# A change to a kernel

A Trainium2 kernel in raw Bass. Each change is traced through the code before it is run; then its result is given, and at the end why.

## The kernel

This version passes the check below. Parts that the changes do not touch are left out, as marked.

~~~python
import concourse.bass as bass
from concourse import mybir
from contextlib import ExitStack
class Steps:
    def __init__(self, sem, names):
        self.sem, self.names = sem, names.split()
    def at(self, round_, name=None):
        n = len(self.names) if name is None else self.names.index(name) + 1
        return round_ * len(self.names) + n
def mixed_layer(nc, x, ctx_in, decay, bonus, gate_w, gate_b, ew1, eb1, ew2, eb2, sw1, sb1, sw2, sb2, out):
    f32, f32r, bf16 = mybir.dt.float32, mybir.dt.float32r, mybir.dt.bfloat16
    i32, u32 = mybir.dt.int32, mybir.dt.uint32
    ALU, ACT, AX = mybir.AluOpType, mybir.ActivationFunctionType, mybir.AxisListType
    P = 128
    B, T, D = x.shape
    E, _, HR = ew1.shape
    S_EXP, _, HS = sw1.shape
    GB = 4
    NQ = B // GB
    TT = 32
    TB = T // TT
    NT = NQ * TB
    QT = GB * T
    NTOK = B * T
    KC = D // P
    CB = D // 32
    CW = CB + KC
    CPS = HS // P
    CH = S_EXP * CPS
    NCH = NQ * CH
# ... lines 31 to 37 left out
    RING = 3
# ... lines 39 to 45 left out
    TH = T // 2
    TS = TH + 1
# ... lines 48 to 56 left out
    xn_dram = nc.dram_tensor("xn_rows", (NTOK, D), f32, kind="Internal").ap()
    table_dram = nc.dram_tensor("slot_table", (TROWS * P, 1), i32, kind="Internal").ap()
    y_dram = nc.dram_tensor("expert_rows", (SLOT_TILES * P, D), f32, kind="Internal").ap()
    keep_dram = nc.dram_tensor("rows_kept", (2, P, TB * D), f32, kind="Internal").ap()
# ... lines 61 to 63 left out
    top = ExitStack()
    with top:
        def sb(name, shape, dt=f32, where=top):
            return where.enter_context(nc.sbuf_tensor(name, shape, dt))
        def sem(name):
            return top.enter_context(nc.semaphore(name))
        token_mem = ExitStack()
        xs = sb("xs", [P, 2, 2, KC, QT], f32r, token_mem)
        xhi, xlo = xs[:, :, 0], xs[:, :, 1]
        X2 = sb("X2", [P, NQ, TB, D], where=token_mem)
        token_mem.close()
        early_mem = ExitStack()
        xf = sb("xf", [P, KC, HQ], where=early_mem)
        pw_a = sb("pw_a", [P, 3, 2, D], where=early_mem)
        sb("tokens_and_first_rows", [P, 2 * KC * QT + 2 * TB * D], where=early_mem)
        pw_b = sb("pw_b", [P, 4, 2, D], where=early_mem)
        early_mem.close()
        EH = E // 2
        last_tokens = 2 * KC * QT
        raw_mem = ExitStack()
        sb("tokens_kept_raw", [P, last_tokens], where=raw_mem)
        e2raw = sb("e2raw", [P, E, D], where=raw_mem)
        raw_mem.close()
        low_mem = ExitStack()
        sb("tokens_kept", [P, last_tokens], where=low_mem)
        e2lo = sb("e2lo", [P, E, D], f32r, low_mem)
        low_mem.close()
        sb("tokens_and_rows", [P, 2 * last_tokens + NQ * TB * D])
        first_mem = ExitStack()
        sb("early_rows", [P, RING, QT], where=first_mem)
        grow0 = sb("grow0", [P, KC, T], where=first_mem)
        boost0 = sb("boost0", [P, KC, T], where=first_mem)
        keep1 = sb("keep1", [P, CB, T1], where=first_mem)
        vp2 = sb("vp2", [P, 2, CB, TT], where=first_mem)
        sb("low_rows", [P, 2 * RING * QT - 2 * KC * T - CB * T1 - 2 * D], where=first_mem)
        pw_c = sb("pw_c", [P, 2, RING, D], where=first_mem)
        first_mem.close()
        ring_mem = ExitStack()
        hf = sb("hf", [P, RING, QT], where=ring_mem)
        hhi = sb("hhi", [P, RING, QT], f32r, ring_mem)
        hlo = sb("hlo", [P, RING, QT], f32r, ring_mem)
        w2hi = sb("w2hi", [P, RING, D], f32r, ring_mem)
        w2lo = sb("w2lo", [P, RING, D], f32r, ring_mem)
        w2_raw = sb("w2_raw", [P, RING, D], where=ring_mem)
        w1hi = sb("w1hi", [P, RING, KC, P], f32r, ring_mem)
        w1lo = sb("w1lo", [P, RING, KC, P], f32r, ring_mem)
        w1_raw = sb("w1_raw", [P, RING, KC, P], where=ring_mem)
        ring_mem.close()
        routed_mem = ExitStack()
        xgT = sb("xgT", [P, 2, KC, P], where=routed_mem)
        e1 = sb("e1", [P, 3, KC, P], where=routed_mem)
        xg_more = sb("xg_more", [P, 4, D], where=routed_mem)
        sb("shared_rows", [P, KC * P], where=routed_mem)
        rf = sb("rf", [P, RB, P], where=routed_mem)
        rhi = sb("rhi", [P, RB, P], f32r, routed_mem)
        ysb = sb("ysb", [P, YB, D], where=routed_mem)
        rlo = sb("rlo", [P, 2, P], f32r, routed_mem)
        routed_mem.close()
        sb("rings", [P, 9 * RING * D])
        ident = sb("ident", [P, P])
# ... lines 124 to 133 left out
        wu = sb("wu", [2 * CW, GB, 32])
        wuT = sb("wuT", [P, 2 * CW])
        w_neg = sb("w_neg", [P, CW])
        w_pos = sb("w_pos", [P, CW])
        w_down = sb("w_down", [P, CW])
        uw = sb("uw", [P, CW])
        cap_uw = sb("cap_uw", [P, CW])
        cap = sb("cap", [P, 1])
        shift = sb("shift", [P, 1])
        carry = sb("carry", [P, 2])
# ... lines 144 to 153 stand in the diff
        st6 = sb("st6", [P, TB, 6])
        mv = sb("mv", [P, TB, 2])
        veps = sb("veps", [P, TB])
        rstd = sb("rstd", [P, TB])
        logits = sb("logits", [P, TB, E])
        gates = sb("gates", [P, TB, E])
        gmax = sb("gmax", [P, TB])
        gsum = sb("gsum", [P, TB])
        grec = sb("grec", [P, TB])
        gt = sb("gt", [P, E])
# ... lines 164 to 187 left out
        zero_mem = ExitStack()
        zero_i = sb("zero_i", [P, (TROWS * P) // P], i32, zero_mem)
        zero_mem.close()
        bias_s = sb("bias_s", [P, D])
        wkv_mem = ExitStack()
        kn = sb("kn", [P, TB, D], where=wkv_mem)
        vin = sb("vin", [P, TB, D], where=wkv_mem)
        grow = sb("grow", [P, CB, T], where=wkv_mem)
        boost = sb("boost", [P, CB, T], where=wkv_mem)
        keep = sb("keep", [P, CB, TS], where=wkv_mem)
        ek = sb("ek", [P, CB, TH], where=wkv_mem)
        vp = sb("vp", [P, CB, TH], where=wkv_mem)
        es = sb("es", [P, CB, TS], where=wkv_mem)
        ev = sb("ev", [P, CB, TS], where=wkv_mem)
        qq = sb("qq", [P, CB, TS], where=wkv_mem)
        pp = sb("pp", [P, CB, TS], where=wkv_mem)
        den = sb("den", [P, CB, TH], where=wkv_mem)
        num = sb("num", [P, CB, TH], where=wkv_mem)
# ... lines 206 to 211 stand in the diff
        weights_mem.close()
        yg = sb("yg", [P, NQ, 2, TB, D])
        rvT = sb("rvT", [1, P], i32)
        NS = SLOT_TILES + 8
        xrow = sb("xrow", [P, NS], i32)
        bslot = sb("bslot", [P, NS])
        slot_mem = ExitStack()
        cmp = sb("cmp", [P, E, TPE], where=slot_mem)
        rv = sb("rv", [P, P], where=slot_mem)
        ohT = sb("ohT", [64, P], where=slot_mem)
# ... lines 222 to 225 left out
        slot_mem.close()
        xg = sb("xg", [P, 4, D])
# ... lines 228 to 230 left out
        acc = [top.enter_context(nc.psum_tensor(f"acc{i}", [P, D], f32)) for i in range(TB)]
        up = [top.enter_context(nc.psum_tensor(f"up{i}", [P, QT], f32)) for i in range(RING)]
        misc = top.enter_context(nc.psum_tensor("misc", [P, 512], f32))
        RANK0 = 256
        t_bank = [misc, up[0]]
# ... lines 236 to 239 left out
        def part(buf, i):
            return flat(buf[:])[:, D * (i % 2):D * (i % 2) + D].rearrange("p (c t) -> p c t", t=TT)
        def state(buf):
            return flat(buf[:])[:, 0:CB * T1].rearrange("p (c t) -> p c t", t=T1)
# ... lines 244 to 260 left out
        x_bank = [misc, misc, acc[2], misc]
# ... lines 262 to 283 left out
        xT_ps, gate_ps, lg_ps, rank_ps = sem("xT_ps"), sem("gate_ps"), sem("lg_ps"), sem("rank_ps")
        b1_ps, cnt_ps, rv_ps, ids_ps, bs_ps = sem("b1_ps"), sem("cnt_ps"), sem("rv_ps"), sem("ids_ps"), sem("bs_ps")
        b1_ok = sem("b1_ok")
        ln1 = Steps(sem("ln1"), "s0 s1 s2 s3 a0 a1 a2 a3 veps n0 n1 n2 n3")
        early1 = Steps(sem("early1"), "s a veps")
        kn_ok = sem("kn_ok")
        early2 = Steps(sem("early2"), "s a veps")
        tab = Steps(sem("tab"), "wu neg pos down uw cap")
        boost_arg = sem("boost_arg")
        tabs0 = Steps(sem("tabs0"), "keep grow boost")
        rec0 = Steps(sem("rec0"), "ln rec")
        tabs = Steps(sem("tabs"), "grow relu boost keep")
        wt = Steps(sem("wt"), "tk tv")
        wkv0 = Steps(sem("wkv0"), "es cq sq h hv den ev cp sp num nt nr y")
        wkv = Steps(sem("wkv"), "es h ev hv cq sq den cp sp num nt nr y ty")
# ... lines 299 to 304 stand in the diff
        pcon = Steps(sem("pcon"), "ramp id0 tri0 id tri ie eb thr ip tok stage z")
        cph = Steps(sem("cph"), "cnt cmp nt tend fin etile move es ctiles ts trow0 rve eq trow oh tri mul shift row")
        tvec = Steps(sem("tvec"), "rvT ohT idf xrow bs")
        pst, cz = sem("pst"), sem("cz")
        rT, rup, ry = sem("rT"), sem("rup"), sem("ry")
        r2hi, r2lo = sem("r2hi"), sem("r2lo")
        r1, rxc, rhh, rff, rhl, rye = sem("r1"), sem("rxc"), sem("rhh"), sem("rff"), sem("rhl"), sem("rye")
        yst = [sem(f"yst{i}") for i in range(YB)]
        comb1, comb2s = sem("comb1"), sem("comb2s")
        block = top.enter_context(nc.Block())
# ... lines 315 to 319 left out
        def chunk_of(c):
            i = c % CH
# ... lines 322 to 334 left out
        def tokens(c):
            return slice(HQ, QT) if late_half(c) else slice(0, QT)
        def last_schedule(step, head, tile, late, final, extra):
            c0 = CH * (NQ - 1)
# ... lines 339 to 354 left out
        e2_order = [e for k in range(CH) for e in e2_at(k)]
        def schedule(q, step, head, half, mid, tile, late=None, final=None, extra=lambda k: None):
            eng = step.engine
            c0 = CH * q
# ... lines 359 to 386 left out
            assert at == c0 + CH
# ... lines 388 to 399 left out
        def _(sp):
# ... lines 401 to 422 left out
            def load_tiles(tiles):
                rows = slice(tiles[0], tiles[-1] + 1)
                for g in range(GB):
                    sp.dma_start(X2[32 * g:32 * g + 32, 0, rows], xq[0, g, :, rows]).then_inc(x_tile[tiles[0]], 16)
            def load_values(tiles):
                rows = slice(tiles[0], tiles[-1] + 1)
                for g in range(GB):
                    sp.dma_start(vin[32 * g:32 * g + 32, rows], vq[0, g, :, rows]).then_inc(v_tile[tiles[0]], 16)
            def load_pre(p):
                sp.dma_start(early_w1(p).rearrange("p (k h) -> p k h", k=KC),
# ... lines 433 to 438 left out
            sp.dma_start(gw_f[:], gate_w.rearrange("(k p) e -> p k e", p=P)).then_inc(c_in, 16)
            sp.dma_start(gb_b[:], gate_b.rearrange("(o e) -> o e", o=1).broadcast_to([P, E])).then_inc(c_in, 16)
            sp.dma_start(b1_rows[:], sb1.rearrange("s (n h) -> (s n) h", h=P)).then_inc(c_in, 16)
# ... lines 442 to 445 left out
            for e, row in ((0, bias_s[:]), (1, bias_g[:, 0])):
                sp.dma_start(row, sb2[e:e + 1].broadcast_to([P, D])).then_inc(s_in, 16)
# ... lines 448 to 451 left out
            for c in range(CH):
# ... lines 453 to 455 left out
                if c == CH // 4:
                    load_rows(2)
                if c == CH - 6:
                    load_ctx(2)
            for q in range(1, NQ):
                last = q == NQ - 1
                c0 = CH * q
                chunks = HOLD - c0 if last else CH
# ... lines 464 to 466 left out
                if last:
# ... lines 468 to 470 left out
                    sp.wait_ge(gate_ps, NQ - 1)
# ... lines 472 to 474 left out
                rounds = 1 + E // 4 if last else (chunks - 3) // 3
# ... lines 476 to 480 left out
                if last:
# ... lines 482 to 496 left out
                for n in range(3 * rounds, chunks):
                    load_w2(c0 + n, c0 + n, n)
                    load_w1(c0 + n + 3, c0 + n + 3, (n + 3) % CH)
            for c in (HOLD, HOLD + 1):
                load_w2(c, c, c % CH)
# ... lines 502 to 504 left out
            for c in range(HOLD, NCH):
                if c >= HOLD + 2:
                    load_w2(c, c, c % CH)
                if c + 3 < NCH:
                    load_w1(c + 3, c + 3, (c + 3) % CH)
# ... lines 510 to 525 left out
        def _(pe):
# ... lines 527 to 530 left out
            def up_product(c, static, q):
# ... lines 532 to 537 left out
                for k in range(KC):
                    last = splits(up[slot][:, tok], (w1hi[:, slot, k], w1lo[:, slot, k]),
                                  (xhi[:, par, k, tok], xlo[:, par, k, tok]), k == 0, k == KC - 1)
                last.then_inc(up_done, 1)
# ... lines 542 to 544 left out
            def routed_T(s):
# ... lines 546 to 548 left out
                for k in range(KC):
                    last = nc.tensor.transpose(t_bank[i][:, P * k:P * k + P], gathered(s)[:, P * k:P * k + P],
                                               ident[:])
                last.then_inc(rT, 1)
# ... lines 553 to 558 left out
            class step:
                engine = pe
                def __new__(cls, c, static=None):
                    static = c if static is None else static
                    q, n = static // CH, static % CH
                    slot = static % RING
                    ahead = static + 2
                    new_block = isinstance(c, int) and ahead % CH == 0 and ahead < NCH
                    more = not isinstance(c, int) or ahead < HOLD or c >= HOLD and ahead < NCH
                    if more and not new_block:
                        up_product(c + 2, ahead, ahead // CH)
# ... lines 570 to 585 left out
                    ends = isinstance(c, int) and n == CH - 1
                    for t in tiles:
                        last = nc.tensor.matmul(acc[t][:], hlo[:, slot, P * t:P * t + P], w2hi[:, slot],
                                                start=False,
                                                stop=ends or isinstance(c, int) and c == HOLD - 1
                                                and acc[t] in y_bank)
                    last.then_inc(down_done, 1)
                    if new_block:
                        block_ready(ahead // CH)
                        up_product(c + 2, ahead, ahead // CH)
            def transpose_x(t, rows, bank):
                pe.wait_ge(norm, t + 1)
                for k in range(KC):
# ... lines 599 to 604 stand in the diff
                    nc.tensor.matmul(misc[:], gw2[:, k], xhi[:, (q + 1) % 2, k], start=k == 0, stop=False)
                    last = nc.tensor.matmul(misc[:], gw2[:, k], xlo[:, (q + 1) % 2, k], start=False, stop=k == KC - 1)
# ... lines 607 to 615 stand in the diff
                nc.tensor.matmul(misc[:, RANK0:RANK0 + E], tri[:], member[:], start=True, stop=False)
                nc.tensor.matmul(misc[:, RANK0:RANK0 + E], ones_bf[:], msum[:], start=False, stop=True)\
                    .then_inc(rank_ps, 1)
            pe.wait_ge(pcon.sem, pcon.at(0, "id"))
            def key_T(i):
                pe.wait_ge(kn_ok, i + 1)
                if i == 2:
                    pe.wait_ge(x2_ok, 1)
                if i == 3:
                    pe.wait_ge(v_ok, TB)
                for k in range(KC):
                    last = nc.tensor.transpose(key_bank[i][:, P * k:P * k + P], kn[:, i, P * k:P * k + P], ident[:])
                last.then_inc(kT_ps, 1)
            def value_T(i):
                pe.wait_ge(v_tile[min(i, 2)], 16 * GB)
                for k in range(KC):
                    last = nc.tensor.transpose(value_bank[i][:, P * k:P * k + P], vin[:, i, P * k:P * k + P], ident[:])
                last.then_inc(vT_ps, 1)
            def result_T(i):
# ... lines 635 to 639 left out
                rows = flat(den[:])[:, D * (i % 2):D * (i % 2) + D]
                for k in range(KC):
                    last = nc.tensor.transpose(result_bank[i][:, P * k:P * k + P], rows[:, P * k:P * k + P], ident[:])
                last.then_inc(yT_ps, 1)
            def early_x(i):
                if i == 0:
                    pe.wait_ge(b1_ok, 1)
# ... lines 647 to 652 left out
            nc.tensor.transpose(misc[:, 0:2 * CW], wu[:].rearrange("b g c -> b (g c)"),
                                ident[0:2 * CW, 0:2 * CW]).then_inc(uw_ps, 1)
# ... lines 655 to 662 left out
            nc.tensor.transpose(misc[:, 0:CH], b1_rows[:], ident[0:CH, 0:CH]).then_inc(b1_ps, 1)
            early_x(0)
            def pre_up_product(n):
# ... lines 666 to 670 left out
                for k in range(KC):
                    last = nc.tensor.matmul(up[n % RING][:, up_piece(n)], early_w1(p)[:, P * k:P * k + P], xf[:, k, P * i:P * i + P],
                                            start=k == 0, stop=k == KC - 1)
                last.then_inc(pre_up, 1)
# ... lines 675 to 700 left out
            for q in range(NQ):
                def head(j, q=q):
                    if j == 0:
                        gate_transpose(q)
                def tile(tb, j, q=q):
                    t = TB * q + tb
                    if j == 0 and q < NQ - 1:
                        pe.wait_ge(gsm.sem, gsm.at(q, "lg"))
                        if not isinstance(t, int) or t:
                            pe.wait_ge(rt.sem, rt.at(t - 1, "rank"))
                        transpose_x(t + TB, xt, misc)
                    if j == 1:
# ... lines 713 to 718 stand in the diff
                        routing_products(t)
                def late(j):
                    if j == 0:
                        pe.wait_ge(rt.sem, rt.at(NT - 1, "msum"))
                        nc.tensor.matmul(misc[:, 0:E], ones_bf[:], msum[:], start=True, stop=True)\
                            .then_inc(cnt_ps, 1)
                    if j == 2:
                        pe.wait_ge(cph.sem, cph.at(0))
                        nc.tensor.transpose(misc[:, 0:P], rv[:], ident[:]).then_inc(rv_ps, 1)
                def final(j):
                    if j == 0:
                        pe.wait_ge(tvec.sem, tvec.at(0, "idf"))
                        nc.tensor.transpose(misc[:, P:2 * P], ids_f[:], ident[:]).then_inc(ids_ps, 1)
                        nc.tensor.matmul(misc[:, 2 * P:3 * P], eb1_at[32:32 + E], ohT[32:32 + E], start=True,
# ... lines 733 to 737 left out
            def routed_up(s):
# ... lines 739 to 741 left out
                for k in range(KC):
                    last = nc.tensor.matmul(r_bank[s % 2][:, 0:P], e1[:, s % 3, k], xgT[:, s % 2, k],
                                            start=k == 0, stop=k == KC - 1)
                last.then_inc(rup, 1)
# ... lines 746 to 777 left out
            for t in range(TB):
                for c in (NCH - 2, NCH - 1):
# ... lines 780 to 782 left out
                    last = nc.tensor.matmul(acc[t][:], hlo[:, slot, tok], w2hi[:, slot], start=False,
                                            stop=c == NCH - 1)
                last.then_inc(tile_ready, 1)
        @block.scalar
        def _(act):
            def split_w1(c, static):
# ... lines 789 to 791 left out
                nc.scalar.copy(w1hi[:, slot], w1_raw[:, slot]).then_inc(w1_hi, 1)
            def split_w2(c, static):
                slot = static % RING
                act.wait_ge(w2_in[slot], 16 * uses(c, static))
                nc.scalar.copy(w2hi[:, slot], w2_raw[:, slot]).then_inc(w2_hi, 1)
            class step:
                engine = act
                def __new__(cls, c, static=None):
                    static = c if static is None else static
                    slot, n = static % RING, static % CH
                    cc = chunk_of(c) if isinstance(c, int) else c - CH * (static // CH)
                    bias, tok = b1_col[:, bass.ds(cc, 1)], tokens(c)
                    last = isinstance(c, int) and c == NCH - 1
                    if last:
                        act.wait_ge(down_done, c - 2)
                        split_w2(c, static)
                    act.wait_ge(b1_ok, 1)
                    act.wait_ge(up_done, c + 1)
                    need(act, down_done, c - 2)
                    nc.scalar.activation(hhi[:, slot, tok], up[slot][:, tok], ACT.Gelu, bias=bias).then_inc(h_hi, 1)
                    act.wait_ge(b1_ok, 1)
                    need(act, h_lo, c - 2)
                    nc.scalar.activation(hf[:, slot, tok], up[slot][:, tok], ACT.Gelu, bias=bias).then_inc(h_full, 1)
                    if not last:
# ... lines 816 to 818 left out
            def wkv_exp(r):
                act.wait_ge(wt.sem, wt.at(r - HT, "tk"))
                act.wait_ge(con.sem, con.at(0, "shift"))
                nc.scalar.activation(ek[:], ek[:], ACT.Exp, bias=shift[:]).then_inc(wexp.sem, 1)
# ... lines 823 to 829 left out
            def early_exp(i):
# ... lines 831 to 834 left out
                nc.scalar.activation(part(ek, i), key_bank[i][:].rearrange("p (c t) -> p c t", t=TT), ACT.Exp,
                                     bias=shift[:]).then_inc(ek_ok, 1)
            def early_values(i):
                act.wait_ge(vT_ps, i + 1)
                nc.scalar.copy(values(i), value_bank[i][:].rearrange("p (c t) -> p c t", t=TT)).then_inc(v_ok, 1)
# ... lines 840 to 844 left out
            def first_keep():
                act.wait_ge(tab.sem, tab.at(0, "neg"))
                nc.scalar.activation(keep1[:, :, 1:].rearrange("p (c g) t -> p c g t", g=GB),
                                     w_neg[:, CB:].unsqueeze(2).unsqueeze(3).broadcast_to([P, KC, GB, TT]), ACT.Exp)\
                    .then_inc(tabs0.sem, 1)
            def first_grow():
                act.wait_ge(tab.sem, tab.at(0, "down"))
                act.wait_ge(pcon.sem, pcon.at(0, "ramp"))
                for b in range(KC):
                    last = nc.scalar.activation(grow0[:, b], ramp[:], ACT.Exp, scale=w_down[:, CB + b:CB + b + 1])
                last.then_inc(tabs0.sem, 1)
# ... lines 856 to 859 left out
            def table_grow(b):
                ins = nc.scalar.activation(grow[:, b], ramp[:], ACT.Exp, scale=w_down[:, b:b + 1])
                if b == CB - 1:
                    ins.then_inc(tabs.sem, 1)
            def table_relu(b):
# ... lines 865 to 867 left out
                ins = nc.scalar.activation(boost[:, b, 1:], ramp[:, 1:], ACT.Relu, bias=cap_uw[:, b:b + 1],
                                           scale=w_pos[:, b:b + 1])
                if b == CB - 1:
                    ins.then_inc(tabs.sem, 1)
            def table_boost():
                act.wait_ge(tabs.sem, tabs.at(0, "relu"))
                nc.scalar.activation(boost[:], boost[:], ACT.Exp, bias=cap[:], scale=-1.0).then_inc(tabs.sem, 1)
            def table_keep():
                nc.scalar.activation(keep[:, :, 1:], w_neg[:, 0:CB].unsqueeze(2).broadcast_to([P, CB, TH]), ACT.Exp)\
                    .then_inc(tabs.sem, 1)
            def gate_exp(q):
                act.wait_ge(gsm.sem, gsm.at(q, "sub"))
                nc.scalar.activation(gates[:], gates[:], ACT.Exp).then_inc(gexp, 1)
            def x_hi(t, par, tb, bank):
                act.wait_ge(xT_ps, t + 1)
                nc.scalar.copy(xhi[:, par, :, bass.ds(P * tb, P)],
                               bank[:].rearrange("p (k n) -> p k n", k=KC)).then_inc(xhi_ok, 1)
            def split_e2(e):
                part = 0 if e < EH else 1 + (e - EH) // 2
                act.wait_ge(e2_in[part], 16 * (2 if part else EH))
                nc.scalar.copy(e2hi[:, e], e2raw[:, e]).then_inc(r2hi, 1)
            nc.scalar.preload_act_table_set("natural_log_exp_and_others")
            for at, vector in ((0, decay), (CW, bonus)):
                act.dma_start(wu[at + CB:at + CW], vector.rearrange("(b g p) -> b g p", g=GB, p=32)).then_inc(uw_in, 16)
                act.dma_start(wu[at:at + CB], vector.rearrange("(b o p) -> b o p", o=1, p=32)
                              .broadcast_to([CB, GB, 32])).then_inc(uw_in, 16)
# ... lines 894 to 896 left out
            def x_full(i):
                act.wait_ge(xT_ps, i + 1)
                nc.scalar.copy(xf[:, :, P * i:P * i + P],
                               x_bank[i][:].rearrange("p (k n) -> p k n", k=KC)).then_inc(xf_ok, 1)
            def x_hi_again(i):
                act.wait_ge(xf_ok, i + 1)
                tok = slice(P * i, P * i + P)
                nc.scalar.copy(xhi[:, 1, :, tok], xf[:, :, tok]).then_inc(xhi_ok, 1)
            def pre_gelu(n):
                p = n % PRE
                act.wait_ge(b1_ok, 1)
                act.wait_ge(pre_up, n + 1 + RING if n < RING else n + 1)
                need(act, pre_down, n - 5)
                nc.scalar.activation(hf[:, n % RING, piece(n)], up[n % RING][:, up_piece(n)], ACT.Gelu,
                                     bias=b1_col[:, p:p + 1]).then_inc(pre_h, 1)
# ... lines 912 to 917 left out
            for b in range(CB // 2 - 1):
                table_grow(b)
            early_reciprocal(0)
            for b in range(CB // 2 - 1, CB):
# ... lines 922 to 926 left out
            nc.scalar.copy(b1_col[:], misc[:, 0:CH]).then_inc(b1_ok, 1)
# ... lines 928 to 969 left out
            for q in range(NQ):
# ... lines 971 to 975 left out
                    if j == 1:
                        nc.scalar.preload_act_table_set("natural_log_exp_and_others")
                        wkv_exp(r)
                        if r == 2:
                            table_keep()
                    if j == 6:
                        nc.scalar.preload_act_table_set("natural_log_exp_and_others")
                        wkv_reciprocal(r)
                def tile(tb, j, q=q):
                    if j == 1 and q < NQ - 1:
# ... lines 986 to 991 stand in the diff
                schedule(q, step, head, half, lambda: None, tile, lambda j: None, extra=extra)
            act.wait_ge(tvec.sem, tvec.at(0))
            act.wait_ge(down_done, HOLD - 2)
            def routed_h(s):
                i, bank = s % RB, r_bank[s % 2]
                b = bslot[:, s:s + 1]
                act.wait_ge(rup, s + 1)
                need(act, ry, s - RB + 1)
                nc.scalar.activation(rhi[:, i], bank[:, 0:P], ACT.Gelu, bias=b).then_inc(rhh, 1)
                need(act, rhl, s - RB + 1)
                nc.scalar.activation(rf[:, i], bank[:, 0:P], ACT.Gelu, bias=b).then_inc(rff, 1)
            def routed_y(s):
# ... lines 1004 to 1006 left out
                nc.scalar.copy(ysb[:, n], y_bank[s % 2][:]).then_inc(rye, 1)
# ... lines 1008 to 1024 left out
        def _(dve):
# ... lines 1026 to 1033 left out
            class step:
                engine = dve
                def __new__(cls, c, static=None):
                    static = c if static is None else static
                    slot = static % RING
                    last = isinstance(c, int) and c == NCH - 1
                    if last:
# ... lines 1041 to 1048 left out
                    if not last:
# ... lines 1050 to 1060 left out
            def after(steps, r, name):
                dve.wait_ge(steps.sem, steps.at(r, name))
            def ln1_stats(q):
# ... lines 1064 to 1071 left out
                V.tensor_scalar(veps[:], mv[:, :, 1], EPS, None, ALU.add).then_inc(ln1.sem, 1)
# ... lines 1073 to 1082 left out
            def early_moments(steps, i):
# ... lines 1084 to 1086 left out
                V.tensor_scalar(veps[:, i:i + 1], mv[:, i, 1:2], EPS, None, ALU.add).then_inc(steps.sem, 1)
# ... lines 1088 to 1112 left out
            def early_times(table, i):
                return table[:, :, TT * i:TT * i + TT].unsqueeze(2).broadcast_to([P, KC, GB, TT])
# ... lines 1115 to 1134 left out
            def early_scan(i):
# ... lines 1136 to 1143 left out
                edo(V.tensor_tensor_scan(flat(state(qq)), flat(keep1[:]), flat(state(es)), 0.0, ALU.mult, ALU.add))
            def early_den(i):
                after(wkv0, i, "hv")
                edo(V.scalar_tensor_tensor(out=part(den, i), in0=part(den, i), scalar=TOP,
                                           in1=state(qq)[:, :, 0:TT], op0=ALU.min, op1=ALU.add))
            def early_ev(i):
                edo(V.tensor_tensor(state(ev)[:, :, 1:], state(es)[:, :, 1:], values(i), ALU.mult))
            def early_num(i):
# ... lines 1152 to 1156 left out
                edo(V.tensor_tensor_scan(flat(state(pp)), flat(keep1[:]), flat(state(ev)), 0.0, ALU.mult, ALU.add))
                after(wkv0, i, "sp")
                edo(V.tensor_tensor(part(num, i), state(pp)[:, :, 0:TT], part(num, i), ALU.add))
            def early_result(i):
# ... lines 1161 to 1163 left out
                edo(V.scalar_tensor_tensor(out=part(yy, i), in0=part(den, i), scalar=-2.0, in1=part(yy, i),
                                           op0=ALU.add, op1=ALU.mult))
# ... lines 1166 to 1168 left out
            def early_add(i):
                dve.wait_ge(yT_ps, i + 1)
                V.tensor_tensor(X2[:, 0, i], X2[:, 0, i], result_bank[i][:], ALU.add).then_inc(x2_ok, 1)
# ... lines 1172 to 1174 left out
            def wkv_key_rows(q, s):
                r, rows = 2 * q + s - 2, bass.ds(TB // 2 * s, TB // 2)
# ... lines 1177 to 1181 left out
                V.transpose(ek[:].rearrange("p c (tb t) -> p c tb t", t=TT),
                            kn[:, rows, :].rearrange("p tb (c k) -> p c tb k", k=32)).then_inc(wt.sem, 1)
            def wkv_value_rows(q, s):
                r, rows = 2 * q + s - 2, bass.ds(TB // 2 * s, TB // 2)
# ... lines 1186 to 1190 left out
                V.transpose(vp[:].rearrange("p c (tb t) -> p c tb t", t=TT),
                            vin[:, rows, :].rearrange("p tb (c k) -> p c tb k", k=32)).then_inc(wt.sem, 1)
            def wkv_part(q, s, part):
                r = 2 * q + s - 2
                times = bass.ds(TH * s, TH)
# ... lines 1196 to 1218 left out
                elif part == 4:
                    after(tabs, 0, "keep")
                    do(V.tensor_scalar(es[:, :, 0:1], qq[:, :, TH:], carry[:, bass.ds(s, 1)], None, ALU.mult))
                    after(wkv, r, "cq")
                    do(V.tensor_tensor_scan(flat(qq[:]), flat(keep[:]), flat(es[:]), 0.0, ALU.mult, ALU.add))
                elif part == 5:
                    after(wkv, r, "sq")
                    do(V.scalar_tensor_tensor(out=den[:], in0=den[:], scalar=TOP, in1=qq[:, :, 0:TH], op0=ALU.min,
                                              op1=ALU.add))
                    do(V.tensor_scalar(ev[:, :, 0:1], pp[:, :, TH:], carry[:, bass.ds(s, 1)], None, ALU.mult))
                elif part == 6:
                    after(wkv, r, "cp")
                    do(V.tensor_tensor_scan(flat(pp[:]), flat(keep[:]), flat(ev[:]), 0.0, ALU.mult, ALU.add))
                    after(wkv, r, "sp")
                    do(V.tensor_tensor(num[:], pp[:, :, 0:TH], num[:], ALU.add))
                elif part == 7:
# ... lines 1235 to 1237 left out
                    do(V.scalar_tensor_tensor(out=yy[:], in0=den[:], scalar=-2.0, in1=yy[:],
                                              op0=ALU.add, op1=ALU.mult))
# ... lines 1240 to 1244 left out
            def wkv_back(q, s):
                r, rows = 2 * q + s - 2, bass.ds(TB // 2 * s, TB // 2)
# ... lines 1247 to 1250 left out
                V.tensor_tensor(X2[:, q, rows, :], X2[:, q, rows, :], yT, ALU.add).then_inc(x2_ok, 1)
            def tdo(ins):
                ins.then_inc(tab.sem, 1)
            def tables():
                dve.wait_ge(uw_ps, 1)
                tdo(V.tensor_copy(wuT[:], misc[:, 0:2 * CW]))
# ... lines 1257 to 1261 left out
                tdo(V.tensor_tensor(uw[:], wuT[:, CW:], w_pos[:], ALU.add))
                after(tab, 0, "uw")
                tdo(V.tensor_scalar(cap_uw[:], uw[:], -1.0, CAP, ALU.mult, ALU.add))
            def ln2_quad(q):
# ... lines 1266 to 1273 left out
                V.tensor_scalar(veps[:], mv[:, :, 1], EPS, None, ALU.add).then_inc(ln2.sem, 1)
            def ln2_apply(q, tb, t, rows):
                dve.wait_ge(rstd2, TB + q)
                dve.wait_ge(xn_out, 16 * t)
                dve.wait_ge(xT_ps, t)
                V.tensor_scalar(rows, X2[:, q, tb], mv[:, tb, 0:1],
                                rstd[:, bass.ds(tb, 1)], ALU.subtract, ALU.mult).then_inc(norm, 1)
            def x_lo(tb, par, t, bank):
                dve.wait_ge(xhi_ok, t + 1)
                tok = bass.ds(P * tb, P)
                V.tensor_tensor(xlo[:, par, :, tok], bank[:].rearrange("p (k n) -> p k n", k=KC),
                                f(xhi[:, par, :, tok]), ALU.subtract).then_inc(xlo_ok, 1)
            def spread(col):
                return col.unsqueeze(2).broadcast_to([P, TB, E])
# ... lines 1288 to 1301 stand in the diff
                V.tensor_tensor(gates[:], logits[:], spread(gmax[:]), ALU.subtract).then_inc(gsm.sem, 1)
            def gates_norm(q):
                dve.wait_ge(gexp, q + 1)
                V.tensor_reduce(gsum[:], gates[:], AX.X, ALU.add).then_inc(gsm.sem, 1)
                after(gsm, q, "sum")
                V.reciprocal(grec[:], gsum[:]).then_inc(gsm.sem, 1)
                after(gsm, q, "rec")
                V.tensor_tensor(gates[:], gates[:], spread(grec[:]), ALU.mult).then_inc(gsm.sem, 1)
            def rdo(ins):
                ins.then_inc(rt.sem, 1)
            def route_pick(q, tb, t):
                after(gsm, q, "gates")
# ... lines 1314 to 1331 left out
                rdo(V.tensor_tensor(member[:], oh[:, 0], oh[:, 1], ALU.add))
            def route_place(t):
                dve.wait_ge(rank_ps, t + 1)
                rdo(V.tensor_tensor(rb[:], misc[:, RANK0:RANK0 + E], ebase[:], ALU.add))
# ... lines 1336 to 1339 left out
                rdo(V.tensor_reduce(posf[:], rsel[:], AX.X, ALU.add))
# ... lines 1341 to 1344 left out
                rdo(V.tensor_tensor(msum[:], msum[:], member[:], ALU.add))
            def route_bias(q, t):
                rows = X2[:].rearrange("p q t d -> p (q t) d")[:, t]
# ... lines 1348 to 1350 left out
                for j in range(2):
                    if j:
                        dve.wait_ge(bias_ok, 3 * t + 1)
                    V.scalar_tensor_tensor(out=rows, in0=bias_g[:, j], scalar=gate[:, bass.ds(2 * t + j, 1)], in1=rows,
                                           op0=ALU.mult, op1=ALU.add).then_inc(bias_ok, 1)
                after(con, 0, "shb")
                dve.wait_ge(bias_ok, 3 * t + 2)
                V.tensor_tensor(rows, rows, bias_s[:], ALU.add).then_inc(bias_ok, 1)
# ... lines 1359 to 1361 left out
            def take_block(q):
                dve.wait_ge(down_done, CH * (q + 1))
                dve.wait_ge(bias_ok, 3 * (TB * (q + 1) - 1))
                for t in range(TB):
                    V.tensor_tensor(X2[:, q, t], X2[:, q, t], acc[t][:], ALU.add).then_inc(acc_free, 1)
# ... lines 1367 to 1380 left out
            const(V.memset(flat(qq[:])[:, CB * T1:], 0.0))
            const(V.memset(flat(pp[:])[:, CB * T1:], 0.0))
            def gate_weights():
# ... lines 1384 to 1386 left out
                const(V.tensor_copy(gw2[:, :, 0:E], gw_f[:]))
                after(con, 0, "ghi")
                const(V.tensor_tensor(gw2[:, :, 32:32 + E], gw_f[:], f(gw2[:, :, 0:E]), ALU.subtract))
            def shared_bias():
                dve.wait_ge(s_in, 16 * S_EXP)
                const(V.tensor_tensor(bias_s[:], bias_s[:], bias_g[:, 0], ALU.add))
# ... lines 1393 to 1456 left out
            for q in range(NQ):
# ... lines 1458 to 1472 left out
                    ln2_quad(q + 1)
                def half(s, j, q=q):
                    wkv_part(q + 1, s, j)
                def tile(tb, j, q=q):
                    t = TB * q + tb
                    if j == 0:
                        if q < NQ - 1:
                            ln2_apply(q + 1, tb, t + TB, xt)
                        route_pick(q, tb, t)
                    if j == 1:
# ... lines 1483 to 1488 stand in the diff
                    if j == 2:
                        route_place(t)
                    if isinstance(tb, int) and tb == TB - 1 and q + 2 < NQ:
                        if j == 2:
                            ln1_stats(q + 2)
                def late(j):
                    if j == 1:
                        slots()
                    if j == 2:
                        route_bias(NQ - 1, NT - 1)
                def cdo(ins):
                    ins.then_inc(cph.sem, 1)
                def slots():
                    dve.wait_ge(cnt_ps, 1)
                    dve.wait_ge(cz, 2)
                    cdo(V.tensor_copy(cnt[:], misc[:, 0:E]))
                    after(cph, 0, "cnt")
                    cdo(V.tensor_tensor(cmp[:], cnt[:].unsqueeze(2).broadcast_to([P, E, TPE]),
                                        thr[:].unsqueeze(1).broadcast_to([P, E, TPE]), ALU.is_gt))
                    after(cph, 0, "cmp")
                    cdo(V.tensor_reduce(nt[:], cmp[:], AX.X, ALU.add))
                    after(cph, 0, "nt")
                    cdo(V.tensor_tensor_scan(tend[:], ones16[:], nt[:], 0.0, ALU.mult, ALU.add))
# ... lines 1512 to 1517 left out
                    cdo(V.tensor_reduce(e_s[:], fin_e[:], AX.X, ALU.add))
                    cdo(V.tensor_tensor(fin_n[:], fin_e[:], nt[:], ALU.mult))
                    after(cph, 0, "ctiles")
                    cdo(V.tensor_reduce(ts[:], fin_n[:], AX.X, ALU.add))
                    cdo(V.scalar_tensor_tensor(out=trow[:], in0=e_s[:], scalar=float(TPE), in1=iota_p[:],
                                               op0=ALU.mult, op1=ALU.add))
                    cdo(V.tensor_scalar(rv[:, 0:1], e_s[:], float(E - 1), None, ALU.min))
                    after(rt, NT - 1, None)
                    cdo(V.tensor_tensor(pick[:], e_all[:].rearrange("p n j -> p (n j)").unsqueeze(2)
                                        .broadcast_to([P, NT * 2, E]),
                                        iota_e[:].unsqueeze(1).broadcast_to([P, NT * 2, E]), ALU.is_equal))
# ... lines 1529 to 1533 left out
                    cdo(V.tensor_tensor(pick[:], pick[:], move[:].unsqueeze(1).broadcast_to([P, NT * 2, E]),
                                        ALU.mult))
                    after(cph, 0, "mul")
                    cdo(V.tensor_reduce(moved[:], pick[:], AX.X, ALU.add))
                    after(cph, 0, "shift")
                    cdo(V.tensor_tensor(row_all[:], pos_all[:], moved[:].rearrange("p (n j) -> p n j", j=2),
                                        ALU.add))
                def final(j):
                    if j == 0:
                        dve.wait_ge(rv_ps, 1)
                        V.tensor_copy(rvT[:], misc[0:1, 0:P]).then_inc(tvec.sem, 1)
                        V.tensor_copy(ohT[32:32 + E], misc[32:32 + E, 0:P]).then_inc(tvec.sem, 1)
                        dve.wait_ge(tab_in, 16)
                        V.tensor_copy(ids_f[0:SLOT_TILES], ids_i[0:SLOT_TILES]).then_inc(tvec.sem, 1)
                    if j == 1:
                        dve.wait_ge(ids_ps, 1)
                        dve.wait_ge(bs_ps, 1)
                        V.tensor_copy(xrow[:], misc[:, P:P + NS]).then_inc(tvec.sem, 1)
                        V.tensor_copy(bslot[:], misc[:, 2 * P:2 * P + NS]).then_inc(tvec.sem, 1)
# ... lines 1553 to 1561 left out
            def routed_x(s):
                dve.wait_ge(rT, s + 1)
                need(dve, rup, s - 1)
                V.tensor_copy(xgT[:, s % 2], t_bank[s % 2][:].rearrange("p (k n) -> p k n", k=KC)).then_inc(rxc, 1)
# ... lines 1566 to 1575 left out
            for t in range(len(y_bank)):
                V.tensor_tensor(X2[:, NQ - 1, t], X2[:, NQ - 1, t], y_bank[t][:], ALU.add).then_inc(acc_free, 1)
# ... lines 1578 to 1584 left out
            def take_rows(k):
# ... lines 1586 to 1590 left out
                for tb in range(TB):
# ... lines 1592 to 1594 left out
                    V.scalar_tensor_tensor(out=X2[:, q, tb], in0=yg[:, q, j, tb], scalar=c_all[:, t, j:j + 1],
                                           in1=X2[:, q, tb], op0=ALU.mult, op1=ALU.add)\
# ... lines 1597 to 1606 left out
            for t in range(TB):
                dve.wait_ge(tile_ready, t + 1)
                V.tensor_tensor(X2[:, NQ - 1, t], X2[:, NQ - 1, t], acc[t][:], ALU.add).then_inc(acc_free, 1)
        @block.gpsimd
        def _(pool):
            G = nc.gpsimd
            def const(ins):
                ins.then_inc(pcon.sem, 1)
            const(G.iota(ramp[:], [[1, T]], base=0, channel_multiplier=0, allow_small_or_imprecise_dtypes=True))
            const(G.memset(ident[:], 0.0))
            const(G.memset(tri[:], 1.0))
            pool.wait_ge(pcon.sem, pcon.at(0, "tri0"))
            const(G.affine_select(out=ident[:], in_=ident[:], compare_op=ALU.not_equal, fill=1.0, base=0,
# ... lines 1620 to 1641 left out
            def store_rows(t, rows):
                pool.wait_ge(norm, t + 1)
                pool.dma_start(xn_tiles[t], rows).then_inc(xn_out, 16)
            def scatter(t):
                need(pool, scat, 32 * t)
                G.tensor_copy(tok_stage[:], tokid[:, bass.ds(t, 1)]).then_inc(pst, 1)
# ... lines 1648 to 1650 left out
                pool.indirect_dma_start(out=table_dram[:, :], out_offset=bass.IndirectOffsetOnAxis(
                    ap=pos_stage[:, 0:1], axis=0), in_=tok_stage[:], in_offset=None).then_inc(scat, 16)
                pool.indirect_dma_start(out=table_dram[:, :], out_offset=bass.IndirectOffsetOnAxis(
                    ap=pos_stage[:, 1:2], axis=0), in_=tok_stage[:], in_offset=None).then_inc(scat, 16)
            def gather_bias(t):
# ... lines 1656 to 1661 left out
                G.tensor_copy(bias_stage[:], at[:, bass.ds(2 * t, 2)]).then_inc(bst, 1)
                pool.wait_ge(bst, t + 1)
                apart(pool)
                for j in range(2):
                    pool.indirect_dma_start(out=bias_g[:, j], out_offset=None, in_=eb2[:, :],
                                            in_offset=bass.IndirectOffsetOnAxis(ap=bias_stage[:, j:j + 1], axis=0))\
# ... lines 1668 to 1672 left out
            def boost_args():
# ... lines 1674 to 1676 left out
                for b in range(KC):
                    last = G.tensor_scalar(boost0[:, b, 1:], ramp[:, 1:], w_down[:, CB + b:CB + b + 1],
                                           uw[:, CB + b:CB + b + 1], ALU.mult, ALU.add)
                last.then_inc(boost_arg, 1)
# ... lines 1681 to 1688 left out
            for i in range(TB):
                store_rows(i, xn[:, i])
                if i + 1 < TB:
                    rstd_tile(early2, i + 1, rstd2)
            pool.wait_ge(tz, 16)
            for q in range(NQ):
                def head(j, q=q):
                    if q < NQ - 1:
                        if j == 0:
                            rstd_quad(q + 1)
                    elif j == 0:
                        pool.wait_ge(xT_ps, NT)
                        pool.wait_ge(xn_out, 16 * NT)
                        G.memset(rv[:], 0.0).then_inc(cz, 1)
                        G.memset(ids_f[:], 0.0).then_inc(cz, 1)
                def mid(q=q):
                    rstd_quad2(q + 1)
                def tile(tb, j, q=q):
                    if j == 0 and q < NQ - 1:
                        store_rows(TB * (q + 1) + tb, xt)
                    if j == 1:
                        gather_bias(TB * q + tb)
                    if j == 2:
                        scatter(TB * q + tb)
                def late(j):
                    if j == 2:
                        pool.wait_ge(cph.sem, cph.at(0))
                        pool.wait_ge(scat, 32 * NT)
                        pool.indirect_dma_start(out=ids_i[0:SLOT_TILES, :], out_offset=None, in_=table_rows[:, :],
                                                in_offset=bass.IndirectOffsetOnAxis(
# ... lines 1719 to 1721 left out
            def gather(s):
                need(pool, rT, s - XGB + 1)
                pool.indirect_dma_start(out=gathered(s), out_offset=None, in_=xn_dram[:, :],
                                        in_offset=bass.IndirectOffsetOnAxis(ap=xrow[:, s:s + 1], axis=0))\
# ... lines 1726 to 1748 left out
            def gather_rows(k):
# ... lines 1750 to 1752 left out
                for tb in range(TB):
                    pool.indirect_dma_start(out=yg[:, q, j, tb], out_offset=None, in_=y_dram[:, :],
                                            in_offset=bass.IndirectOffsetOnAxis(
# ... lines 1756 to 1778 left out
~~~

## The check

Each version is built for the chip and then run in the instruction-level simulator with its race detector on. The run must end, and the outputs must be finite and agree with the reference within bounds. A version can fail by a data race, a semaphore race, a deadlock, NaN or inf, wrong values, a read of memory that it has not written, or a refusal by the build. The simulator fills memory that was never written with NaN and refuses most reads of bytes that still belong to an earlier tile.

## Change 1, to the kernel above

~~~diff
--- before.py
+++ after.py
@@ -144,10 +144,13 @@
         gw_f = sb("gw_f", [P, KC, E])
         gw2 = sb("gw2", [P, KC, P], f32r)
         gb_b = sb("gb_b", [P, E])
-        b1_rows = sb("b1_rows", [CH, P])
+        b1_mem = ExitStack()
+        b1_rows = sb("b1_rows", [CH, P], where=b1_mem)
+        b1_mem.close()
+        gw4 = sb("gw4", [P, KC, 32])
         b1_col = sb("b1_col", [P, CH])
         eb1_at = sb("eb1_at", [64, P])
-        lgT = sb("lgT", [64, D])
+        lgT = sb("lgT", [P, D])
         bias_g = sb("bias_g", [P, 2, D])
         bias_at = sb("bias_at", [P, NT, 2], i32)
         bias_stage = sb("bias_stage", [P, 2], i32)
@@ -206,6 +209,10 @@
         yy = sb("yy", [P, CB, TH], where=wkv_mem)
         ramp = sb("ramp", [P, T], where=wkv_mem)
         wkv_mem.close()
+        copy_mem = ExitStack()
+        sb("rows_to_den", [P, 6 * TB * D // 2 + 2 * CB * T + 5 * CB * TS], where=copy_mem)
+        xq4 = sb("xq4", [P, KC, QT], where=copy_mem)
+        copy_mem.close()
         weights_mem = ExitStack()
         ew1_sb = sb("ew1_sb", [P, E, KC, P], where=weights_mem)
         e2hi = sb("e2hi", [P, E, D], f32r, weights_mem)
@@ -299,6 +306,7 @@
         wexp = Steps(sem("wexp"), "e ln rec")
         ln2 = Steps(sem("ln2"), "s0 s1 s2 s3 a0 a1 a2 a3 veps")
         norm, xlo_ok, x2_ok = sem("norm"), sem("xlo_ok"), sem("x2_ok")
+        gw4_ok, xq_ok = sem("gw4_ok"), sem("xq_ok")
         gsm = Steps(sem("gsm"), "parts high lg max sub sum rec gates")
         rt = Steps(sem("rt"), "gt max idx idxf c e bi o1 o2 mem rank m1 m2 pos pint pall msum")
         con = Steps(sem("con"), "keep0 keep1 first0 boost0 cap shift c0 c1 half ms ones o16 gz qz pz ghi glo shb")
@@ -599,6 +607,13 @@
                     last = nc.tensor.transpose(bank[:, P * k:P * k + P], rows[:, P * k:P * k + P], ident[:])
                 last.then_inc(xT_ps, 1)
             def gate_product(q):
+                if q:
+                    pe.wait_ge(gw4_ok, 2)
+                    pe.wait_ge(xq_ok, TB * q)
+                    for k in range(KC):
+                        last = nc.tensor.matmul(misc[32 * k:32 * k + 32], gw4[:, k], xq4[:, k], start=True, stop=True)
+                    last.then_inc(gate_ps, 1)
+                    return
                 pe.wait_ge(con.sem, con.at(0, "glo"))
                 block_ready(q)
                 for k in range(KC):
@@ -607,9 +622,10 @@
                 last.then_inc(gate_ps, 1)
             def gate_transpose(q):
                 pe.wait_ge(gsm.sem, gsm.at(q, "parts"))
+                rows = P if q else 64
                 for tb in range(TB):
-                    last = nc.tensor.transpose(misc[:, 64 * tb:64 * tb + 64], lgT[:, P * tb:P * tb + P],
-                                               ident[0:64, 0:64])
+                    last = nc.tensor.transpose(misc[:, rows * tb:rows * tb + rows], lgT[0:rows, P * tb:P * tb + P],
+                                               ident[0:rows, 0:rows])
                 last.then_inc(lg_ps, 1)
             def routing_products(t):
                 pe.wait_ge(rt.sem, rt.at(t, "mem"))
@@ -713,6 +729,7 @@
                         if q < NQ - 1:
                             pe.wait_ge(xhi_ok, t + TB + 1)
                             pe.wait_ge(xlo_ok, t + TB + 1)
+                            pe.wait_ge(xq_ok, t + 1)
                         else:
                             pe.wait_ge(gsm.sem, gsm.at(q, "lg"))
                             pe.wait_ge(rt.sem, rt.at(t - 1, "msum"))
@@ -986,6 +1003,8 @@
                         if q:
                             act.wait_ge(up_done, CH * q)
                         x_hi(TB * (q + 1) + tb, q % 2, tb, misc)
+                        nc.scalar.copy(xq4[:, :, bass.ds(P * tb, P)],
+                                       misc[:].rearrange("p (k n) -> p k n", k=KC)).then_inc(xq_ok, 1)
                 def extra(k):
                     for e in e2_at(k):
                         split_e2(e)
@@ -1288,14 +1307,27 @@
             def gate_parts(q):
                 dve.wait_ge(gate_ps, q + 1)
                 after(con, 0, None)
-                V.tensor_copy(lgT[:], misc[0:64]).then_inc(gsm.sem, 1)
+                if q:
+                    V.tensor_copy(lgT[:], misc[:]).then_inc(gsm.sem, 1)
+                    return
+                V.tensor_copy(lgT[0:64], misc[0:64]).then_inc(gsm.sem, 1)
+                dve.wait_ge(b1_ok, 1)
+                V.memset(gw4[:], 0.0).then_inc(gw4_ok, 1)
+                dve.wait_ge(gw4_ok, 1)
+                V.tensor_copy(gw4[:, :, 0:E], gw_f[:]).then_inc(gw4_ok, 1)
             def gates_max(q):
                 dve.wait_ge(lg_ps, q + 1)
-                both = misc[:, 0:64 * TB].rearrange("p (t e) -> p t e", e=64)
-                V.tensor_tensor(logits[:], both[:, :, 0:E],
-                                gb_b[:].unsqueeze(1).broadcast_to([P, TB, E]), ALU.add).then_inc(gsm.sem, 1)
-                after(gsm, q, "high")
-                V.tensor_tensor(logits[:], logits[:], both[:, :, 32:32 + E], ALU.add).then_inc(gsm.sem, 1)
+                bias = gb_b[:].unsqueeze(1).broadcast_to([P, TB, E])
+                if q:
+                    parts = misc[:].rearrange("p (t g e) -> p t e g", g=KC, e=32)
+                    V.tensor_reduce(logits[:], parts[:, :, 0:E], AX.X, ALU.add).then_inc(gsm.sem, 1)
+                    after(gsm, q, "high")
+                    V.tensor_tensor(logits[:], logits[:], bias, ALU.add).then_inc(gsm.sem, 1)
+                else:
+                    both = misc[:, 0:64 * TB].rearrange("p (t e) -> p t e", e=64)
+                    V.tensor_tensor(logits[:], both[:, :, 0:E], bias, ALU.add).then_inc(gsm.sem, 1)
+                    after(gsm, q, "high")
+                    V.tensor_tensor(logits[:], logits[:], both[:, :, 32:32 + E], ALU.add).then_inc(gsm.sem, 1)
                 after(gsm, q, "lg")
                 V.tensor_reduce(gmax[:], logits[:], AX.X, ALU.max).then_inc(gsm.sem, 1)
                 after(gsm, q, "max")
@@ -1483,6 +1515,7 @@
                         if q < NQ - 1:
                             if q:
                                 dve.wait_ge(up_done, CH * q)
+                            dve.wait_ge(xq_ok, t + 1)
                             x_lo(tb, q % 2, t + TB, misc)
                         if not isinstance(t, int) or t:
                             route_bias(q, t - 1)
~~~

### Trace

1. The diff, hunk by hunk.
 - `b1_rows` moves into `b1_mem`, which closes at once. `gw4` [P, KC, 32] f32 follows at the same address. `lgT` grows from 64 to 128 partitions.
 - `copy_mem`: a filler, then `xq4` [P, KC, QT] f32, laid over the `wkv_mem` addresses.
 - New semaphores `gw4_ok` and `xq_ok`.
 - `gate_product(q)` for q>0: fp32 matmuls into four quadrants of `misc`, without the `con` and `block_ready` waits.
 - `gate_transpose`: 128-row transposes for q>0.
 - PE tile j=1: added wait on `xq_ok`.
 - ACT tile j=1: added copy of `misc` into `xq4`, `xq_ok` += 1.
 - DVE `gate_parts` and `gates_max`: two forms; q=0 also fills `gw4`.
 - DVE tile j=1: added wait on `xq_ok` before `x_lo`.

2. Sizes. `misc` is [P, 512] and is viewed as `"p (k n)"` with k=KC, n=P, so KC=4 and D=512. `up` is [P, QT] in a bank and tiles cut P each, so QT=512, T=128, TB=4. CB=16, TH=64, TS=65. `tend` is scanned with `ones16` against `nt`, which suggests E=16. B is not printed. Code such as `load_rows(2)`, `q + 2 < NQ` and `rows_kept` with 2 blocks suggests NQ=4 (B=16). At NQ=8, `X2` and `yg` alone would take 64+128 KiB per partition, leaving too little for the rings.

3. `gw4` over `b1_rows`: could the memset hit rows still being read? `b1_rows` is read by the PE transpose that raises `b1_ps`, and ACT copies the result with `.then_inc(b1_ok, 1)`. DVE runs `dve.wait_ge(b1_ok, 1)` before the memset. The copy then waits for `gw4_ok` 1, and PE waits for 2. `gw_f` was already read by `gate_weights` in `con`. Both bytes and order are closed.

4. New matmul: `misc[32 * k:32 * k + 32]`, lhsT [128, 32], rhs [128, 512], `start=True`. The Trainium skill's PSUM page states that the start flag clears one bank on the quadrants written only, so k=0..3 (partitions 0, 32, 64, 96) do not clear each other. Output is 512 fp32, exactly one bank. Legal.

5. Partial sums: `lgT[:]` takes 128 rows = (g, e) with g=4, e=32. The transposes put tile tb at columns 128·tb. `"p (t g e) -> p t e g"` with a reduction over X sums g for e<E. That is the full product over D. `gsm` still gets one increment for "parts", "high" and "lg", so counts hold.

6. Does PE overwrite `misc` while `x_lo` still reads it, now that `block_ready` is skipped? PE tile tb=3, j=1 waits `xlo_ok` and `xhi_ok` at t+TB+1 before `routing_products`, and PE matmuls complete in program order. If `gate_product(q+1)` is issued after the tiles, `x_lo` is covered. Its call site, and the wait for the last `rank` read, are left out; no fault can be read from that.

7. Bank clash of ACT's second `misc` read with DVE: `x_lo` now waits `xq_ok` ≥ t+1. For q=0, tb=0 that is 1, raised by the new copy. For q=2, tb=3, t=11, it is 12 = 3·4. `gate_product(3)` waits 12. Counts agree, and no cycle appears: the ACT copy needs only `xT_ps`.

8. Address of `xq4`. `wkv_mem` before `den`, in floats: kn 2048, vin 2048, grow 2048, boost 2048, keep/es/ev/qq/pp 5·1040=5200, ek and vp 2048; sum 15440. The filler is 6·1024+4096+5200=15440. So `xq4` is [15440, 17488), exactly `den` and `num`.

9. Against wkv: ACT writes `xq4` after `xT_ps`, which follows `norm`, which follows the ln2 statistics over `X2` after `wkv_back`. So den/num of block q+1 are finished. The next block's `wkv_part` on DVE presumably follows its `gate_parts`, which waits `gate_ps`; the head's lines are left out. No fault follows there.

10. `weights_mem` starts at the same base. With E=16, `ew1_sb` is [0, 8192) and `e2hi` [8192, 16384), so experts 14 and 15 overlap `xq4`. Could `split_e2` write there before `gate_product(3)` reads? ACT's own `gate_exp(3)` waits `gsm` "sub", which follows `gate_ps` 4, and steps from the third on wait an `up_done` that PE raises after that product. Late experts follow both if the left-out order is ascending.

11. The same base also holds `yg` and the slot buffers after it. `yg` is NQ·2·4·512 = 16384 floats, then `rvT` 128, `xrow` and `bslot` NS each (about 55 with roughly 47 slot tiles), `cmp` E·TPE (16·16=256), then `rv` [P, P]: about [16878, 17006). That lies inside `xq4`: the tail of k=2 and the start of k=3. With E=8 the start is still near 16730, also inside.

12. Who writes `rv` first? Pool's last head, j=0: `pool.wait_ge(xT_ps, NT)`, `pool.wait_ge(xn_out, 16 * NT)`, `G.memset(rv[:], 0.0)`. Before the change, these waits sufficed: den/num were finished by then. Now `xq4` lives there until `gate_product(NQ - 1)` has read it.

13. Does anything else hold the memset back? Pool issues it after `scatter(11)`. That needs positions from `route_place(11)`, hence `rank_ps` 12, hence PE's wait for `xq_ok` 12: ACT's writes to `xq4` are ordered ahead of it. The PE reads are not: `gate_product(3)` comes after `routing_products(11)` on PE, and the chain to Pool stops at `rank_ps`. No printed Pool wait names `gate_ps` or a later `gsm`. The first DVE wait that closes the other direction, `cz`, comes later.

14. So the memset of `rv` on Pool and the matmul's read of `xq4[:, 2]` and `xq4[:, 3]` touch the same bytes with no printed order. If the memset landed first, some logits of the last block would also be wrong, but the unordered pair itself is met first.

15. Weighing: the copies, counts, quadrant writes and `gw4` close. The overlap with `rv` rests on NQ=4, inferred rather than printed, and on no hidden wait in Pool's left-out schedule. The forecast is a data race between Pool's `rv` memset and the last gate product's read of `xq4`.

Verdict before the run: it fails with a data race (chance of passing: 27 in 100).

### Result

The version read memory that it had not written, or went out of bounds.

~~~text
RuntimeError: Attempt to read data for sbuf tensor xq4 (id: 126) accessed memory that's potentially conflicting with
  - rv (line 67, 
~~~

## Trying a fix

Steps 11 to 14 found it: the message, cut after `rv (line 67, `, names `xq4` as the tensor read and `rv` as the conflicting one. Pool needs a wait for all `NQ` gate products; placed before both memsets, it keeps `xq4` where it is.

~~~diff
--- before.py
+++ after.py
@@ -1733,4 +1733,5 @@
                         pool.wait_ge(xT_ps, NT)
                         pool.wait_ge(xn_out, 16 * NT)
+                        pool.wait_ge(gate_ps, NQ)
                         G.memset(rv[:], 0.0).then_inc(cz, 1)
                         G.memset(ids_f[:], 0.0).then_inc(cz, 1)
~~~

`gate_ps` reaches `NQ` only when the last matmul of `gate_product(NQ - 1)` completes, so every read of `xq4` precedes the memset. That product likely comes before the last block's `gate_transpose` and needs only Pool work issued earlier, so no cycle should arise. The remaining risk is a second overlap that the first hid, such as `e2hi` for experts 14 and 15, whose order rests on left-out lines. Chance of passing: 80 in 100.

The patched version passed the check.

The pass confirms that the wait removes the refusal without a deadlock; the patched version was not run on a chip. The patch cures the fault and keeps all of the change. The message is cut after `rv`, the address of `ids_f` stands in left-out lines, and the wait precedes both memsets, so the pass does not tell whether `ids_f` also overlapped `xq4`. It gives up the overlap of Pool's two memsets with the last gate product. The forecast guessed at left-out lines for the product's place; the `e2hi` overlap it feared raised no failure.

## Why change 1 failed

The deciding rule is in the stated check: most reads of bytes that now belong to another tensor are refused, this matmul's read among them. Before the change, the product read none of the bytes under `rv`, and Pool's waits on `xT_ps` and `xn_out` came after the last use of `den` and `num`.

A chip could be harmed too: the engines run unsynchronized, so the zeros can replace columns of `xq4` before the product reads them, giving wrong logits for the last block. That harm was not run.

The trace in hindsight. Steps 11 to 13 reached the right pair; step 14 misjudged the class. It said "the unordered pair itself is met first", assuming without checking that the detector would speak before the ownership rule. With the memset first, the matmul's read meets the refusal. Step 14 considered that order but drew only wrong logits from it.

Step 11's "about [16878, 17006)" rests on inferred E, NQ and TPE and on roughly 47 slot tiles; the message confirms an overlap, not those offsets. Step 13's "The first DVE wait that closes the other direction, `cz`" is loose: `cz` makes DVE wait for Pool's memsets and orders nothing about the product.

Step 7's "the ACT copy needs only `xT_ps`" is false: for q above 0, ACT runs `act.wait_ge(up_done, CH * q)` before `x_hi` and the copy. DVE already had the same wait before `x_lo`, and the patched version shows that it closes no cycle. The trace named no second fault. Its closing of `split_e2` in step 10 rests partly on left-out lines; the patched version keeps that layout and passed.

To carry over. When a buffer is laid over memory that later tensors reuse, check that each write under a later name to the shared bytes is ordered, by its own wait or through others, after the new buffer's last read of them. If such a write can come first, forecast the refused read as well as the race.
